# A change to a kernel

A Trainium2 kernel in raw Bass. Each change is traced through the code before it is run; then its result is given, and at the end why.

## The inputs

From the reference program:

~~~python
kernel_name = 'mk_prb_d1_jaxref_r8_1775c2'
~~~

The reference program's inputs, by name, type and shape:

~~~text
L0_attn_hidden_states: float32 [8, 256, 128]
L0_attn_Wq: float32 [128, 128]
L0_attn_Wf: float32 [128, 128]
L0_attn_Wi: float32 [128, 128]
L0_attn_g_weight: float32 [128]
L0_attn_Wo: float32 [128, 128]
L0_ffn_centroids: float32 [8, 128]
L0_ffn_Wp: float32 [128, 128]
L0_ffn_bp: float32 [128]
L0_ffn_W1: float32 [8, 128, 512]
L0_ffn_b1: float32 [8, 512]
L0_ffn_W2: float32 [8, 512, 128]
L0_ffn_b2: float32 [8, 128]
~~~

## The kernel

This version passes the check below. Parts that the changes do not touch are left out, as marked.

~~~python
from contextlib import ExitStack
import numpy as np
import concourse.bass as bass
from concourse import mybir
F32 = mybir.dt.float32
F32R = mybir.dt.float32r
I32 = mybir.dt.int32
U32 = mybir.dt.uint32
ALU = mybir.AluOpType
ACT = mybir.ActivationFunctionType
AX = mybir.AxisListType
P = 128
def gla_and_routed_experts(
    nc: bass.Bass,
    x_in: bass.AP,
    wq_in: bass.AP,
    wf_in: bass.AP,
    wi_in: bass.AP,
    gw_in: bass.AP,
    wo_in: bass.AP,
    cent_in: bass.AP,
    wp_in: bass.AP,
# ... lines 23 to 28 left out
):
    BATCH, T, D = x_in.shape
    H = 8
    DK = D // H
    E, _, F = w1_in.shape
    N = BATCH * T
    NB = N // P
    GB = 2
    G = BATCH // GB
    GT = GB * T
    BPG = GT // P
    TOPK = 2
    TILES = (N * TOPK + E * (P - 1)) // P
    FC = F // P
    RING = 4
    BANK = 512
    TP = T + 2
    LN_EPS = RMS_EPS = 1e-5
    MAX_NORM, BALL_EPS, NORM_CAP = 0.95, 1e-7, 0.99
    ARG_MIN = float(np.float32(1.0) + np.float32(BALL_EPS))
    FAR = 1e30
    RSQRT_GUESS = float(0x5F3759DF)
    NEWTON = 3
    RMS_STEPS = 3 + 3 * NEWTON
    QUERIES_AT = 3
    DIFFERENCES_AT = (1, 4, 7)
    ROUTING_EACH = 2
    RANK_AT = 9
    ON_POOL = (9, 11, 13)
    WARM = 20
    QSCALE = float(DK) ** -0.5
    assert D == P and GB == 2 and GT == BANK and F == BANK and TILES == 39 and DK * H == D
    ROWS_OUT = TOPK * N
    xs_dram = nc.dram_tensor("rows_by_expert", (TILES * P, D + 1), F32).ap()
    ys_dram = nc.dram_tensor("expert_rows_out", (ROWS_OUT, D), F32).ap()
    with ExitStack() as ctx:
        def sb(name, shape, dt=F32):
            return ctx.enter_context(nc.sbuf_tensor(name, shape, dt))
        def sem(name):
            return ctx.enter_context(nc.semaphore(name))
        pair = [ctx.enter_context(nc.psum_tensor(f"pair{i}", [P, GB, BANK], F32)) for i in range(2)]
        bank = [pair[i // 2][:, i % 2, :] for i in range(4)]
        bank += [ctx.enter_context(nc.psum_tensor(f"bank{i}", [P, BANK], F32)) for i in range(4, 8)]
        x_sb = sb("x_sb", [P, NB, D])
        xn = sb("xn", [P, NB, D + 1])
        xn_t = sb("xn_t", [P, G, GT])
        acc = x_sb
        stats = sb("stats", [P, NB, 6])
# ... lines 77 to 79 left out
        halves = sb("halves", [P, NB])
        wq = sb("wq", [P, D])
        wf = sb("wf", [P, D])
        wi = sb("wi", [P, D])
        wp = sb("wp", [P, D])
        wo = sb("wo", [P, D])
        gwo = sb("gwo", [P, D])
        gw = sb("gw", [P, 1])
        bp = sb("bp", [P, 1])
        w1 = sb("w1", [P, E, F])
        w2 = sb("w2", [P, E, FC * D])
        b1_rows = sb("b1_rows", [E * FC, P])
        b1 = sb("b1", [P, E, FC])
        b2 = sb("b2", [P, E, D])
        ident = sb("ident", [P, P])
        ones = sb("ones", [P, P])
        before = sb("before", [P, P])
        head_ones = sb("head_ones", [P, D])
        spread = sb("spread", [P, DK, D], F32R)
        gather = sb("gather", [P, DK, D])
        no_rows = sb("no_rows", [P, D + 1])
        iota_e = sb("iota_e", [P, E])
        iota_e8 = sb("iota_e8", [P, E])
        tile_row = sb("tile_row", [1, TILES])
        not_first = sb("not_first", [P, E, NB])
        q_t = sb("q_t", [P, G, GT])
        gate = sb("gate", [P, BATCH, TP])
        v_t = sb("v_t", [P, BATCH, TP + 1])
        dv_f = sb("dv_f", [P, 2, GB, TP])
        dv_hi = sb("dv_hi", [P, BATCH, TP], F32R)
        dv_lo = sb("dv_lo", [P, BATCH, TP], F32R)
        sig_q = sb("sig_q", [P, 2, GT])
        state = sb("state", [P, 4, GB, TP])
        qstate = sb("qstate", [P, 2, GT])
        q_v = sb("q_v", [P, GT])
        o_t = sb("o_t", [P, GT])
        o_sq = sb("o_sq", [P, GT])
        norm2 = sb("norm2", [P, BPG])
        rms = sb("rms", [P, 3, BPG])
        xp_t = sb("xp_t", [P, 2, GT])
        xp_sq = sb("xp_sq", [P, NB, D])
        xnorm = sb("xnorm", [P, NB])
        cent = sb("cent", [E, D])
        cent_sq = sb("cent_sq", [E, D])
        cent_p = sb("cent_p", [E, D])
        cent_s = sb("cent_s", [E, 4])
        cp_t = sb("cp_t", [P, E])
# ... lines 127 to 151 left out
        xs_t = [sb(f"xs_t{i}", [P, P]) for i in range(2)]
        hg = [xn_t[:, i, :] for i in range(RING)]
        hb = [sb(f"hb{i}", [P, F]) for i in range(2)]
        yb = [sb(f"yb{i}", [P, D]) for i in range(RING)]
        y_rows = sb("y_rows", [P, TOPK, NB, D])
        spread_f = y_rows[:, 0, :, :]
        s_x = [sem(f"s_x{g}") for g in range(G)]
        s_wproj = sem("s_wproj")
        s_wexp = sem("s_wexp")
        s_wo = sem("s_wo")
        s_cent = sem("s_cent")
        s_const = sem("s_const")
        s_zero = sem("s_zero")
        s_zfill = sem("s_zfill")
# ... lines 166 to 170 left out
        s_fp = sem("s_fp")
        s_ip = sem("s_ip")
        s_qp = sem("s_qp")
# ... lines 174 to 176 left out
        s_rp = sem("s_rp")
        s_gate = sem("s_gate")
        s_v = sem("s_v")
        s_sigq = sem("s_sigq")
        s_q = sem("s_q")
        s_dvf = sem("s_dvf")
        s_dvh = sem("s_dvh")
        s_dvl = sem("s_dvl")
        s_gwo = sem("s_gwo")
        s_cp = sem("s_cp")
        s_cpt = sem("s_cpt")
        s_cpe = sem("s_cpe")
        s_route = sem("s_route")
        s_rank = sem("s_rank")
        s_pos = sem("s_pos")
        s_ended = sem("s_ended")
# ... lines 193 to 199 left out
        s_red = sem("s_red")
        s_qsum = sem("s_qsum")
        s_qv = sem("s_qv")
        s_ot = sem("s_ot")
# ... lines 204 to 231 left out
        LAG = 3
        ROUNDS = (TILES - LAG) // RING
        assert ROUNDS * RING + LAG == TILES
        def multiplied(n):
            if isinstance(n, int) and n < DK:
                if n in ON_POOL:
                    return s_qs_pool, ON_POOL.index(n) + 1
                return s_qs, n + 1 - len([m for m in ON_POOL if m < n])
            return s_qs, n + 1 - len(ON_POOL)
# ... lines 241 to 243 left out
        def _(sp):
            for g in range(G):
                sp.dma_start(x_sb[:, g * BPG:(g + 1) * BPG, :], x_rows[:, g * BPG:(g + 1) * BPG, :]).then_inc(s_x[g], 16)
                if g == 0:
                    sp.dma_start(cent[:], cent_in).then_inc(s_cent, 16)
            sp.dma_start(b1_rows[:], b1_in.rearrange("e (c p) -> (e c) p", p=P)).then_inc(s_b1in, 16)
            sp.wait_ge(s_zero, 1)
            sp.dma_start(xs_dram.rearrange("(n p) d -> p n d", p=P),
                         no_rows[:].unsqueeze(1).to_broadcast([P, TILES, D + 1])).then_inc(s_zfill, 16)
            sp.dma_start(wo[:], wo_in).then_inc(s_wo, 16)
            sp.dma_start(gw[:], gw_in.rearrange("(p o) -> p o", o=1)).then_inc(s_wo, 16)
            sp.dma_start(w1[:], w1_in.rearrange("e d f -> d e f")).then_inc(s_wexp, 16)
# ... lines 256 to 259 left out
            def load_rows(t, u):
                sp.dma_start(xs[u][:], xs_dram[bass.ds(t * P, P), :]).then_inc(s_xs[u], 16)
# ... lines 262 to 277 left out
            for g in range(G):
                for k in range(TOPK):
                    sp.dma_start(y_rows[:, k, g * BPG:(g + 1) * BPG, :], ys_rows[:, k, g * BPG:(g + 1) * BPG, :]).then_inc(s_yg[g], 16)
            def store(first, last):
                sp.dma_start(out_rows[:, first:last, :], acc[:, first:last, :]).then_inc(s_out, 16)
            for g in range(G - 1):
                sp.wait_ge(s_fin, g + 1)
# ... lines 285 to 291 left out
        def _(pool):
            step = [0]
            def link(ins):
                step[0] += 1
                ins.then_inc(s_const, 1)
                pool.wait_ge(s_const, step[0])
            nc.gpsimd.memset(ones[:], 1.0).then_inc(s_const, 1)
            step[0] += 1
            link(nc.gpsimd.memset(ident[:], 0.0))
            link(nc.gpsimd.affine_select(out=ident[:], in_=ident[:], compare_op=ALU.not_equal, fill=1.0,
                                         base=0, pattern=[[-1, P]], channel_multiplier=1))
            link(nc.gpsimd.memset(v_t[:, :, 0:1], 0.0))
            link(nc.gpsimd.memset(v_t[:, :, T + 1:TP + 1], 0.0))
            link(nc.gpsimd.memset(gate[:, :, 0:1], 0.0))
            link(nc.gpsimd.memset(gate[:, :, T + 1:TP], 0.0))
            link(nc.gpsimd.memset(no_rows[:, 0:D], 0.0))
            nc.gpsimd.memset(no_rows[:, D:D + 1].bitcast(I32), ROWS_OUT).then_inc(s_zero, 1)
            link(nc.gpsimd.affine_select(out=before[:], in_=ones[:], compare_op=ALU.is_gt, fill=0.0,
                                         base=0, pattern=[[1, P]], channel_multiplier=-1))
            link(nc.gpsimd.iota(iota_e[:], [[1, E]], base=0, channel_multiplier=0, allow_small_or_imprecise_dtypes=True))
            link(nc.gpsimd.iota(iota_e8[:], [[1, E]], base=E, channel_multiplier=0, allow_small_or_imprecise_dtypes=True))
            link(nc.gpsimd.iota(tile_row[:], [[P, TILES]], base=0, channel_multiplier=0, allow_small_or_imprecise_dtypes=True))
            link(nc.gpsimd.memset(not_first[:], 1.0))
            link(nc.gpsimd.memset(not_first[:, :, 0], 0.0))
            ho = head_ones[:].rearrange("p (h d) -> p h d", h=H)
            link(nc.gpsimd.affine_select(out=ho, in_=ones[:].rearrange("p (h d) -> p h d", h=H), compare_op=ALU.is_ge,
                                         fill=0.0, base=0, pattern=[[-DK, H], [0, DK]], channel_multiplier=1))
            link(nc.gpsimd.affine_select(out=ho, in_=ho, compare_op=ALU.is_ge,
                                         fill=0.0, base=DK - 1, pattern=[[DK, H], [0, DK]], channel_multiplier=-1))
            link(nc.gpsimd.affine_select(out=gather[:].rearrange("p j (h d) -> p j h d", h=H),
                                         in_=ho.unsqueeze(1).to_broadcast([P, DK, H, DK]),
                                         compare_op=ALU.is_equal, fill=0.0, base=0,
                                         pattern=[[1, DK], [0, H], [-1, DK]], channel_multiplier=0))
            link(nc.gpsimd.memset(spread_f, 0.0))
            link(nc.gpsimd.affine_select(out=spread[:].rearrange("p j (h d) -> p j h d", h=H),
                                         in_=spread_f.rearrange("p j (h d) -> p j h d", h=H),
                                         compare_op=ALU.not_equal, fill=1.0, base=0,
                                         pattern=[[-1, DK], [-DK, H], [0, DK]], channel_multiplier=1))
            def differences(g):
                bs = slice(g * GB, (g + 1) * GB)
                pool.wait_ge(s_v, g + 1)
                nc.gpsimd.tensor_tensor(dv_f[:, g % 2], v_t[:, bs, 0:TP], v_t[:, bs, 1:TP + 1], ALU.subtract).then_inc(s_dvf, 1)
                pool.wait_ge(s_dvf, g + 1)
                pool.wait_ge(s_dvh, g + 1)
                nc.gpsimd.tensor_tensor(dv_lo[:, bs, :], dv_f[:, g % 2], dv_hi[:, bs, :].bitcast(F32), ALU.subtract).then_inc(s_dvl, 1)
            differences(0)
            for j in range(DK):
                if j in ON_POOL:
                    pool.wait_ge(s_q, 1)
                    pool.wait_ge(s_scan, j + 1)
                    pool.wait_ge(s_red, j - 1)
                    nc.gpsimd.tensor_tensor(qstate[:, j % 2].rearrange("p (b t) -> p b t", b=GB), state[:, j % 4, :, 1:T + 1],
                                            q_t[:, 0, :].rearrange("p (b t) -> p b t", b=GB), ALU.mult).then_inc(s_qs_pool, 1)
                if j in DIFFERENCES_AT:
                    differences(DIFFERENCES_AT.index(j) + 1)
            pool.wait_ge(s_xn, G)
            for k in range(TOPK):
                if k > 0:
                    pool.wait_ge(s_sent, 16 * k * NB)
                nc.gpsimd.iota(xn[:, :, D].bitcast(I32), [[P, NB]], base=k * N, channel_multiplier=1).then_inc(s_ids, 1)
                pool.wait_ge(s_ids, k + 1)
                if k == 0:
                    pool.wait_ge(s_pos, 1)
                    pool.wait_ge(s_zfill, 16)
                for n in range(NB):
                    nc.gpsimd.indirect_dma_start(
                        out=xs_dram, out_offset=bass.IndirectOffsetOnAxis(ap=pos[:, k, n:n + 1], axis=0),
                        in_=xn[:, n, :], in_offset=None).then_inc(s_sent, 16)
            pool.wait_ge(s_ended, 1)
            half = E // 2
            while half:
# ... lines 363 to 369 left out
            def return_rows(t, u):
                pool.wait_ge(s_yb, t + 1)
                pool.reg_add(limit, last_row, 0)
                nc.gpsimd.indirect_dma_start(
                    out=ys_dram, out_offset=bass.IndirectOffsetOnAxis(ap=place_y[u][:, 0:1], axis=0),
                    in_=yb[u][:], in_offset=None, bounds_check=pool.snap(limit, min_val=0, max_val=ROWS_OUT - 1), oob_is_err=False).then_inc(s_ys[u], 16)
            with pool.Fori(0, ROUNDS) as i:
                for u in range(RING):
                    return_rows(RING * i + u, u)
            for t in range(RING * ROUNDS, TILES):
                return_rows(t, t % RING)
            pool.wait_ge(s_acc, G - 1)
            for g in range(G):
                ns = slice(g * BPG, (g + 1) * BPG)
                pool.wait_ge(s_ysc, g + 1)
                nc.gpsimd.tensor_tensor(y_rows[:, 0, ns, :], y_rows[:, 0, ns, :], y_rows[:, 1, ns, :], ALU.add).then_inc(s_ysum, 1)
                pool.wait_ge(s_ysum, g + 1)
                nc.gpsimd.tensor_tensor(acc[:, ns, :], acc[:, ns, :], y_rows[:, 0, ns, :], ALU.add).then_inc(s_fin, 1)
        IDENT, EDGES, CONSTS = 3, 7, 19
        TURN_BANK = (0, 1, 2, 3)
        PP_BANK = (6, 4, 6, 4)
        I_F_Q_BANKS = ((3, 4, 5),) + ((6, 6, 6),) * (G - 1)
        @block.scalar
        def _(act):
            act.dma_start(wi[:], wi_in).then_inc(s_wproj, 16)
            act.dma_start(wf[:], wf_in).then_inc(s_wproj, 16)
            act.dma_start(wq[:], wq_in).then_inc(s_wproj, 16)
            act.dma_start(wp[:], wp_in).then_inc(s_wproj, 16)
            act.dma_start(bp[:], bp_in.rearrange("(p o) -> p o", o=1)).then_inc(s_wproj, 16)
            def channel_major(g):
                act.wait_ge(s_xtp, g + 1)
                nc.scalar.copy(xn_t[:, g, :], bank[TURN_BANK[g]][:]).then_inc(s_xnt, 1)
            def routing_projection(g):
                act.wait_ge(s_wproj, 16 * 5)
                act.wait_ge(s_pp, g + 1)
                if g >= 2:
                    act.wait_ge(s_rp, g - 1)
                nc.scalar.activation(xp_t[:, g % 2], bank[PP_BANK[g]][:], ACT.Identity, bias=bp[:, 0:1]).then_inc(s_xp, 1)
            def token_norms(g):
                act.wait_ge(s_xpt, g + 1)
                for j in range(BPG):
                    n = g * BPG + j
                    last = nc.scalar.activation(xp_sq[:, n, :], bank[5][:, j * D:(j + 1) * D], ACT.Square, accum_out=xnorm[:, n:n + 1])
                last.then_inc(s_xnorm, 1)
            def attention_projections(g):
                bs = slice(g * GB, (g + 1) * GB)
                b_i, b_f, b_q = I_F_Q_BANKS[g]
                act.wait_ge(s_ip, g + 1)
                if g == 0:
                    act.wait_ge(s_const, EDGES)
                nc.scalar.copy(v_t[:, bs, 1:T + 1], bank[b_i][:].rearrange("p (b t) -> p b t", b=GB)).then_inc(s_v, 1)
                act.wait_ge(s_fp, g + 1)
                nc.scalar.activation(gate[:, bs, 1:T + 1], bank[b_f][:].rearrange("p (b t) -> p b t", b=GB),
                                     ACT.Sigmoid).then_inc(s_gate, 1)
                act.wait_ge(s_dvf, g + 1)
                nc.scalar.copy(dv_hi[:, bs, :], dv_f[:, g % 2]).then_inc(s_dvh, 1)
                act.wait_ge(s_qp, g + 1)
                if g >= 2:
                    act.wait_ge(s_q, g - 1)
                nc.scalar.activation(sig_q[:, g % 2], bank[b_q][:], ACT.Sigmoid).then_inc(s_sigq, 1)
            channel_major(0)
            attention_projections(0)
            routing_projection(0)
            channel_major(1)
            channel_major(2)
            routing_projection(1)
            token_norms(0)
            channel_major(3)
            routing_projection(2)
            token_norms(1)
            routing_projection(3)
            token_norms(2)
            token_norms(3)
            act.wait_ge(s_wo, 32)
            nc.scalar.activation(gwo[:], wo[:], ACT.Copy, scale=gw[:, 0:1]).then_inc(s_gwo, 1)
            def attention(g):
                act.wait_ge(s_turned, g + 1)
                for j in range(BPG):
                    last = nc.scalar.activation(o_sq[:, j * D:(j + 1) * D], bank[6][:, j * D:(j + 1) * D], ACT.Square,
                                                accum_out=norm2[:, j:j + 1])
                last.then_inc(s_ms, 1)
            def turn(s, u):
                act.wait_ge(s_tr, s + 1)
                nc.scalar.copy(xs_t[u % 2][:], bank[5 - u % 2][:, 0:P]).then_inc(s_xst, 1)
            def gelu(t, u):
                act.wait_ge(s_hb, t + 1)
                nc.scalar.activation(hg[u], hb[u % 2][:], ACT.Gelu).then_inc(s_hg, 1)
            for g in range(1, G):
                attention_projections(g)
            with act.Fori(1, G - 1) as g:
                attention(g - 1)
            turn(0, 0)
            turn(1, 1)
            gelu(0, 0)
            act.wait_ge(s_l1, 1)
            turn(2, 2)
            attention(G - 2)
            gelu(1, 1)
            def steps(i):
                for u in range(RING):
                    s = RING * i + LAG + u
                    act.wait_ge(s_l1, s - 1)
                    turn(s, (LAG + u) % RING)
                    if not isinstance(s, int) or s > 4:
                        act.wait_ge(s_l2, s - 4)
                    gelu(s - 1, (LAG + u - 1) % RING)
            steps(0)
            with act.Fori(1, ROUNDS) as i:
                steps(i)
            act.wait_ge(s_l2, TILES - 4)
            gelu(TILES - 1, (TILES - 1) % RING)
            for g in range(G):
                act.wait_ge(s_yg[g], 16 * TOPK)
                for k in range(TOPK):
                    for n in range(g * BPG, (g + 1) * BPG):
# ... lines 485 to 488 left out
        def _(pe):
            pe.wait_ge(s_const, 1)
            for _ in range(WARM):
                nc.tensor.matmul(bank[5][:, 0:P], ones[:], ones[:], start=True, stop=True)
            pe.wait_ge(s_const, IDENT)
            def turn_group(g):
                pe.wait_ge(s_xn, g + 1)
                for j in range(BPG):
                    last = nc.tensor.transpose(bank[TURN_BANK[g]][:, j * P:(j + 1) * P], xn[:, g * BPG + j, 0:D], ident[:])
                last.then_inc(s_xtp, 1)
            def distances(g):
                pe.wait_ge(s_xp, g + 1)
                if g == 0:
                    pe.wait_ge(s_q, 1)
                else:
                    pe.wait_ge(s_xnorm, g)
# ... lines 505 to 507 left out
                for j in range(BPG):
                    c = (g * BPG + j) * E
                    last = nc.tensor.matmul(bank[7][:, c:c + E], xp_t[:, g % 2, j * P:(j + 1) * P], cp_t[:], start=True, stop=True)
                last.then_inc(s_rp, 1)
            turn_group(0)
            pe.wait_ge(s_cp, 1)
            nc.tensor.transpose(bank[7][:, 0:E], cent_p[:], ident[0:E, 0:E]).then_inc(s_cpe, 1)
            pe.wait_ge(s_cpt, 1)
            nc.tensor.matmul(bank[7][:, E:2 * E], ones[:], cp_sq[:], start=True, stop=True).then_inc(s_cpe, 1)
            pe.wait_ge(s_b1in, 16)
            nc.tensor.transpose(bank[7][:, 2 * E:2 * E + E * FC], b1_rows[:], ident[0:E * FC, 0:E * FC]).then_inc(s_b1t, 1)
            pe.wait_ge(s_wproj, 16 * 5)
            pe.wait_ge(s_xnt, 1)
            for w, b, done in zip((wi, wf, wq), I_F_Q_BANKS[0], (s_ip, s_fp, s_qp)):
                nc.tensor.matmul(bank[b][:], w[:], xn_t[:, 0, :], start=True, stop=True).then_inc(done, 1)
            def routing_product(g):
                pe.wait_ge(s_xnt, g + 1)
                nc.tensor.matmul(bank[PP_BANK[g]][:], wp[:], xn_t[:, g, :], start=True, stop=True).then_inc(s_pp, 1)
            routing_product(0)
            turn_group(1)
            turn_group(2)
            pe.wait_ge(s_v, 1)
            routing_product(1)
            pe.wait_ge(s_b1, 1)
            distances(0)
            pe.wait_ge(s_gate, 1)
            turn_group(3)
            routing_product(2)
            distances(1)
            routing_product(3)
            def projections():
                for g in range(1, G):
                    for w, b, done, used, n in zip((wi, wf, wq), I_F_Q_BANKS[g], (s_ip, s_fp, s_qp), (s_q, s_v, s_gate), (g, g + 1, g + 1)):
                        pe.wait_ge(used, n)
                        nc.tensor.matmul(bank[b][:], w[:], xn_t[:, g, :], start=True, stop=True).then_inc(done, 1)
                        yield
            def ranks():
                pe.wait_ge(s_route, 1)
                pe.wait_ge(s_qv, 1)
                chosen = r_big[9][:].rearrange("p n e -> p (n e)")
                nc.tensor.matmul(bank[5][:, 0:NB * E], before[:], chosen, start=True, stop=True)
                nc.tensor.matmul(bank[5][:, NB * E:2 * NB * E], ones[:], chosen, start=True, stop=True).then_inc(s_rank, 1)
            def spread_v(g, j, done=s_vb):
                for b in range(GB):
                    rows = [d[:, bass.ds(g * GB + b, 1), :].rearrange("p o t -> p (o t)") for d in (dv_hi, dv_lo)]
                    ps = bank[2 * (j % 2) + b][:, BANK - TP:BANK] if b == 0 else bank[2 * (j % 2) + b][:, 0:TP]
                    nc.tensor.matmul(ps, spread[:, j, :], rows[0], start=True, stop=False)
                    last = nc.tensor.matmul(ps, spread[:, j, :], rows[1], start=False, stop=True)
                last.then_inc(done, 1)
            def project():
                for j in range(BPG):
                    last = nc.tensor.transpose(bank[6][:, j * D:(j + 1) * D], o_t[:, j * P:(j + 1) * P], ident[:])
                last.then_inc(s_turned, 1)
                for j in range(BPG):
                    last = nc.tensor.matmul(bank[7][:, j * D:(j + 1) * D], o_t[:, j * P:(j + 1) * P], gwo[:],
                                            start=True, stop=True)
                last.then_inc(s_att, 1)
            later = projections()
            def attention(g, first, last):
                def sum_q():
                    nc.tensor.matmul(bank[5][:], head_ones[:], q_t[:, bass.ds(g, 1), :].rearrange("p o t -> p (o t)"),
                                     start=True, stop=True).then_inc(s_qsum, 1)
                if not first:
                    sum_q()
                for j in range(DK):
                    if j + 3 < DK or not last:
                        if first and j + 3 == DK:
                            pe.wait_ge(s_dvl, G)
                        pe.wait_ge(s_scan, g * DK + j + 2)
                        if j + 3 < DK:
                            spread_v(g, j + 3)
                        else:
                            spread_v(g + 1, j + 3 - DK)
                    pe.wait_ge(*multiplied(g * DK + j))
                    if j == 0 and not first:
                        pe.wait_ge(s_ot, g)
                    nc.tensor.matmul(bank[4][:], gather[:, j, :], qstate[:, j % 2], start=(j == 0),
                                     stop=(j == DK - 1)).then_inc(s_red, 1)
                    if j == 2 and not first and not last:
                        pe.wait_ge(s_ot, g)
                        project()
                    if first and j == 0:
                        pe.wait_ge(s_xnorm, G)
                        sum_q()
                    if first:
                        next(later, None)
                    if j == RANK_AT and first:
                        ranks()
            pe.wait_ge(s_const, CONSTS)
            pe.wait_ge(s_dvl, 1)
            spread_v(0, 0)
# ... lines 599 to 601 left out
            distances(3)
            pe.wait_ge(s_scan, 1)
            spread_v(0, 2)
            attention(0, True, False)
            pe.wait_ge(s_pos, 1)
            pe.wait_ge(s_q, G)
            pe.wait_ge(s_gwo, 1)
            with pe.Fori(1, G - 1) as g:
                attention(g, False, False)
            def turn(s, u):
                nc.tensor.transpose(bank[5 - u % 2][:, 0:P], xs[u][:, 0:D], ident[:]).then_inc(s_tr, 1)
            def layer1(t, u):
                pe.wait_ge(s_xst, t + 1)
                pe.wait_ge(s_w1, t + 1)
                for c in range(FC):
                    last = nc.tensor.matmul(bank[2 + u % 2][:, c * P:(c + 1) * P], w1_now[u % 2][:, c * P:(c + 1) * P],
                                            xs_t[u % 2][:], start=True, stop=True)
                last.then_inc(s_l1, 1)
            def layer2(t, u, e):
                pe.wait_ge(s_hg, t + 1)
                for c in range(FC):
                    last = nc.tensor.matmul(bank[u % 2][:, 0:D], hg[u][:, c * P:(c + 1) * P],
                                            w2[:, bass.ds(e, 1), c * D:(c + 1) * D].rearrange("p o f -> p (o f)"),
                                            start=(c == 0), stop=(c == FC - 1))
                last.then_inc(s_l2, 1)
            def experts(t, n):
                regs = [pe.alloc_register(f"expert_{k}_{next(serial)}") for k in range(n)]
                pe.load(regs, own[0:1, bass.ds(t, n)])
                return [pe.snap(r, min_val=0, max_val=E - 1) for r in regs]
# ... lines 631 to 633 left out
            turn(0, 0)
            pe.wait_ge(s_ot, G - 1)
            pe.wait_ge(s_xs[1], 16)
            turn(1, 1)
# ... lines 638 to 669 left out
            attention(G - 1, False, True)
            pe.wait_ge(s_ot, G)
            project()
        @block.vector
        def _(dve):
            chain = [0]
            def link(ins):
                chain[0] += 1
                ins.then_inc(s_dve, 1)
                dve.wait_ge(s_dve, chain[0])
            V = nc.vector
            def rsqrt(y, x, t):
                yield V.tensor_scalar(t.bitcast(I32), x.bitcast(I32), 1, None, ALU.logical_shift_right)
                yield V.tensor_scalar(y.bitcast(I32), t.bitcast(I32), -1.0, RSQRT_GUESS, ALU.mult, ALU.add)
                for _ in range(NEWTON):
                    yield V.tensor_tensor(t, y, y, ALU.mult)
                    yield V.scalar_tensor_tensor(out=t, in0=t, scalar=-0.5, in1=x, op0=ALU.mult, op1=ALU.mult)
                    yield V.scalar_tensor_tensor(out=y, in0=t, scalar=1.5, in1=y, op0=ALU.add, op1=ALU.mult)
            def layernorm(first, last, between):
                for g in range(first, last):
                    dve.wait_ge(s_x[g], 16)
# ... lines 691 to 709 left out
            def settled(ins):
                chain[0] += 1
                ins.then_inc(s_dve, 1)
                return chain[0]
# ... lines 714 to 748 left out
            def queries(g):
                dve.wait_ge(s_sigq, g + 1)
                V.scalar_tensor_tensor(out=q_t[:, g, :], in0=bank[I_F_Q_BANKS[g][2]][:], scalar=QSCALE, in1=sig_q[:, g % 2],
                                       op0=ALU.mult, op1=ALU.mult).then_inc(s_q, 1)
            fill = centroids()
            layernorm(0, 1, fill)
# ... lines 755 to 758 left out
            def tok(i):
                return r_tok[i][:].unsqueeze(2).to_broadcast([P, NB, E])
            def exp(a):
                return a[:].unsqueeze(1).to_broadcast([P, NB, E])
# ... lines 763 to 874 left out
            def places(hot):
# ... lines 876 to 889 left out
                SH = P.bit_length() - 1
# ... lines 891 to 919 left out
                V.tensor_tensor(own_f[:], pad_f[0:1, 1, :].unsqueeze(1).to_broadcast([1, TILES, E]),
                                tile_row[:].unsqueeze(2).to_broadcast([1, TILES, E]), ALU.is_le).then_inc(s_ended, 1)
            def scans(g, j):
                n = g * DK + j
                dve.wait_ge(s_vb, n + 1)
                if not isinstance(n, int) or n >= 4:
                    dve.wait_ge(*multiplied(n - 4))
                V.tensor_tensor_scan(state[:, j % 4].rearrange("p b t -> p (b t)"),
                                     gate[:, bass.ds(g * GB, GB), :].rearrange("p b t -> p (b t)"),
                                     pair[j % 2][:].rearrange("p b t -> p (b t)")[:, BANK - TP:BANK + TP], 0.0, ALU.mult, ALU.add).then_inc(s_scan, 1)
            def times_q(g, j):
                n = g * DK + j
                dve.wait_ge(s_scan, n + 1)
                if not isinstance(n, int) or n >= 2:
                    dve.wait_ge(s_red, n - 1)
                V.tensor_tensor(qstate[:, j % 2].rearrange("p (b t) -> p b t", b=GB), state[:, j % 4, :, 1:T + 1],
                                q_t[:, bass.ds(g, 1), :].rearrange("p o (b t) -> p (o b) t", b=GB),
                                ALU.mult).then_inc(s_qs, 1)
            def finish(g):
                done = RMS_STEPS * g
                dve.wait_ge(s_ms, g + 1)
                V.tensor_scalar(rms[:, 0, :], norm2[:], 1.0 / D, RMS_EPS, ALU.mult, ALU.add).then_inc(s_rms, 1)
                yield
                dve.wait_ge(s_rms, done + 1)
                for k, ins in enumerate(rsqrt(rms[:, 1, :], rms[:, 0, :], rms[:, 2, :])):
                    ins.then_inc(s_rms, 1)
                    yield
                    dve.wait_ge(s_rms, done + k + 2)
                dve.wait_ge(s_att, g + 1)
                for j in range(BPG):
                    if j > 0:
                        yield
                    n = bass.ds(g * BPG + j, 1)
                    ins = V.scalar_tensor_tensor(out=acc[:, n, :].rearrange("p o d -> p (o d)"), in0=bank[7][:, j * D:(j + 1) * D],
                                                 scalar=rms[:, 1, j:j + 1], in1=x_sb[:, n, :].rearrange("p o d -> p (o d)"),
                                                 op0=ALU.mult, op1=ALU.add)
                    if isinstance(g, int) and g == G - 1 and j == BPG // 2 - 1:
                        ins.then_inc(s_half, 1)
                ins.then_inc(s_acc, 1)
            def add_up(g):
                dve.wait_ge(s_red, (g + 1) * DK)
                dve.wait_ge(s_qv, g + 1)
                V.tensor_tensor(o_t[:], bank[4][:], q_v[:], ALU.add).then_inc(s_ot, 1)
            def attention(g, first, last, between, start, each):
                for j in range(DK):
                    if j + 1 < DK:
                        scans(g, j + 1)
                    elif not last:
                        if first:
                            dve.wait_ge(s_gate, G)
                        scans(g + 1, 0)
                    if j == 0 and not first and not last:
                        add_up(g - 1)
                    if j >= start:
                        for _ in range(each):
                            next(between, None)
                    if not first or j not in ON_POOL:
                        times_q(g, j)
                    if first and j % 3 == 0 and QUERIES_AT <= j < QUERIES_AT + 3 * (G - 1):
                        queries((j - QUERIES_AT) // 3 + 1)
                    if j >= start:
                        for _ in range(each):
                            next(between, None)
                    if j == 1:
                        if not first:
                            dve.wait_ge(s_ot, g)
                        dve.wait_ge(s_qsum, g + 1)
                        V.tensor_tensor(q_v[:].rearrange("p (b t) -> p b t", b=GB), bank[5][:].rearrange("p (b t) -> p b t", b=GB),
                                        v_t[:, bass.ds(g * GB, GB), 2:T + 2], ALU.mult).then_inc(s_qv, 1)
                for _ in between:
                    pass
            dve.wait_ge(s_gate, 1)
            scans(0, 0)
            attention(0, True, False, routing(), 0, ROUTING_EACH)
            dve.wait_ge(*multiplied(ON_POOL[-1]))
            with dve.Fori(1, G - 1) as g:
                attention(g, False, False, finish(g - 1), 4, 1)
            def take_weights(t, u, e):
                V.tensor_copy(w1_now[u % 2][:], w1[:, bass.ds(e, 1), :].rearrange("p o f -> p (o f)")).then_inc(s_w1, 1)
            def take_places(t, u):
                V.tensor_copy(place[u][:], xs[u][:, D:D + 1].bitcast(U32)).then_inc(s_place, 1)
            def bias1(t, u, e):
                dve.wait_ge(s_l1, t + 1)
                V.tensor_tensor(hb[u % 2][:].rearrange("p (c t) -> p c t", c=FC), bank[2 + u % 2][:].rearrange("p (c t) -> p c t", c=FC),
                                b1[:, bass.ds(e, 1), :].rearrange("p o c -> p (o c)").unsqueeze(2).to_broadcast([P, FC, P]),
                                ALU.add).then_inc(s_hb, 1)
            def bias2(t, u, e):
                dve.wait_ge(s_place, t + 1)
                V.tensor_copy(place_y[u][:], place[u][:])
                dve.wait_ge(s_l2, t + 1)
                V.tensor_tensor(yb[u][:], bank[u % 2][:, 0:D], b2[:, bass.ds(e, 1), :].rearrange("p o f -> p (o f)"), ALU.add).then_inc(s_yb, 1)
            def experts(t, n):
                regs = [dve.alloc_register(f"expert_{k}_{next(serial)}") for k in range(n)]
                dve.load(regs, own[0:1, bass.ds(t, n)])
                return [dve.snap(r, min_val=0, max_val=E - 1) for r in regs]
# ... lines 1015 to 1027 left out
            def between(i):
                if isinstance(i, int):
                    next(last_finish, None)
# ... lines 1031 to 1065 left out
_INS = ["L0_attn_hidden_states", "L0_attn_Wq", "L0_attn_Wf", "L0_attn_Wi", "L0_attn_g_weight", "L0_attn_Wo",
        "L0_ffn_centroids", "L0_ffn_Wp", "L0_ffn_bp", "L0_ffn_W1", "L0_ffn_b1", "L0_ffn_W2", "L0_ffn_b2"]
def kernel(**inputs):
# ... lines 1069 to 1074 left out
    for name in _INS:
        a = _np.ascontiguousarray(inputs[name])
        arrays[f"in_{name}_dram"] = a
        args.append(nc.dram_tensor(f"in_{name}_dram", a.shape, _mybir.dt.from_np(a.dtype), kind="ExternalInput").ap())
    shape = inputs["L0_attn_hidden_states"].shape
    args.append(nc.dram_tensor("out_0_dram", shape, _mybir.dt.float32, kind="ExternalOutput").ap())
# ... lines 1081 to 1084 left out
~~~

## The check

Each version is built for the chip and then run in the instruction-level simulator with its race detector on. The run must end, and the outputs must be finite and agree with the reference within bounds. A version can fail by a data race, a semaphore race, a deadlock, NaN or inf, wrong values, a read of memory that it has not written, or a refusal by the build. The simulator fills memory that was never written with NaN and refuses most reads of bytes that still belong to an earlier tile. The race detector takes semaphore waits and drains, with what follows from them, as order. Queue order serves between TensorE's matmuls and transposes, except in the row-tile case below; on another engine it does not order a compute instruction's write after an earlier compute instruction's read, whatever the distance. It also counts as data races, when nothing orders them, two engines on one PSUM bank and 32-partition quadrant, reads included; two matmuls from different row tiles of one tiling mode into one bank and quadrant; and two Pool instructions in which different Q7 cores both read or both write the same 16 partitions, the cores being counted from each operand's start partition. A wait on an engine's compute instruction covers its earlier compute instructions. Most reads of SBUF or PSUM bytes last written under another tensor's name are refused, padding included.

## Change 1, to the kernel above

~~~diff
--- before.py
+++ after.py
@@ -49,6 +49,8 @@
     FAR = 1e30
     RSQRT_GUESS = float(0x5F3759DF)
     NEWTON = 3
+    QUAD = 4
+    QUADS = DK // QUAD
     RMS_STEPS = 3 + 3 * NEWTON
     QUERIES_AT = 3
     DIFFERENCES_AT = (1, 4, 7)
@@ -84,6 +86,7 @@
         wp = sb("wp", [P, D])
         wo = sb("wo", [P, D])
         gwo = sb("gwo", [P, D])
+        gwo_q = wo
         gw = sb("gw", [P, 1])
         bp = sb("bp", [P, 1])
         w1 = sb("w1", [P, E, F])
@@ -96,7 +99,8 @@
         before = sb("before", [P, P])
         head_ones = sb("head_ones", [P, D])
         spread = sb("spread", [P, DK, D], F32R)
-        gather = sb("gather", [P, DK, D])
+        head_of = sb("head_of", [P, H])
+        gather = sb("gather", [P, QUADS, QUAD * H])
         no_rows = sb("no_rows", [P, D + 1])
         iota_e = sb("iota_e", [P, E])
         iota_e8 = sb("iota_e8", [P, E])
@@ -110,14 +114,16 @@
         dv_lo = sb("dv_lo", [P, BATCH, TP], F32R)
         sig_q = sb("sig_q", [P, 2, GT])
         state = sb("state", [P, 4, GB, TP])
-        qstate = sb("qstate", [P, 2, GT])
+        qstate = sb("qstate", [P, 2 * QUAD, GT])
         q_v = sb("q_v", [P, GT])
         o_t = sb("o_t", [P, GT])
         o_sq = sb("o_sq", [P, GT])
         norm2 = sb("norm2", [P, BPG])
         rms = sb("rms", [P, 3, BPG])
         xp_t = sb("xp_t", [P, 2, GT])
-        xp_sq = sb("xp_sq", [P, NB, D])
+        xp_sq = sb("xp_sq", [P, BPG, D])
+        wi_q = sb("wi_q", [P, D])
+        turn_q = sb("turn_q", [P, P])
         xnorm = sb("xnorm", [P, NB])
         cent = sb("cent", [E, D])
         cent_sq = sb("cent_sq", [E, D])
@@ -155,6 +161,8 @@
         yb = [sb(f"yb{i}", [P, D]) for i in range(RING)]
         y_rows = sb("y_rows", [P, TOPK, NB, D])
         spread_f = y_rows[:, 0, :, :]
+        def by_quad(a):
+            return a.rearrange("p (h q c) -> p c q h", h=H, c=QUAD)
         s_x = [sem(f"s_x{g}") for g in range(G)]
         s_wproj = sem("s_wproj")
         s_wexp = sem("s_wexp")
@@ -183,6 +191,8 @@
         s_dvh = sem("s_dvh")
         s_dvl = sem("s_dvl")
         s_gwo = sem("s_gwo")
+        s_gwp = sem("s_gwp")
+        s_wiq = sem("s_wiq")
         s_cp = sem("s_cp")
         s_cpt = sem("s_cpt")
         s_cpe = sem("s_cpe")
@@ -313,20 +323,22 @@
             link(nc.gpsimd.iota(tile_row[:], [[P, TILES]], base=0, channel_multiplier=0, allow_small_or_imprecise_dtypes=True))
             link(nc.gpsimd.memset(not_first[:], 1.0))
             link(nc.gpsimd.memset(not_first[:, :, 0], 0.0))
-            ho = head_ones[:].rearrange("p (h d) -> p h d", h=H)
-            link(nc.gpsimd.affine_select(out=ho, in_=ones[:].rearrange("p (h d) -> p h d", h=H), compare_op=ALU.is_ge,
-                                         fill=0.0, base=0, pattern=[[-DK, H], [0, DK]], channel_multiplier=1))
-            link(nc.gpsimd.affine_select(out=ho, in_=ho, compare_op=ALU.is_ge,
-                                         fill=0.0, base=DK - 1, pattern=[[DK, H], [0, DK]], channel_multiplier=-1))
-            link(nc.gpsimd.affine_select(out=gather[:].rearrange("p j (h d) -> p j h d", h=H),
-                                         in_=ho.unsqueeze(1).to_broadcast([P, DK, H, DK]),
-                                         compare_op=ALU.is_equal, fill=0.0, base=0,
-                                         pattern=[[1, DK], [0, H], [-1, DK]], channel_multiplier=0))
+            link(nc.gpsimd.affine_select(out=head_of[:], in_=ones[:, 0:H], compare_op=ALU.is_ge,
+                                         fill=0.0, base=0, pattern=[[-DK, H]], channel_multiplier=1))
+            link(nc.gpsimd.affine_select(out=head_of[:], in_=head_of[:], compare_op=ALU.is_ge,
+                                         fill=0.0, base=DK - 1, pattern=[[DK, H]], channel_multiplier=-1))
+            link(nc.gpsimd.tensor_copy(head_ones[:].rearrange("p (r h) -> p r h", h=H),
+                                       head_of[:].unsqueeze(1).to_broadcast([P, DK, H])))
+            link(nc.gpsimd.memset(gather[:], 0.0))
+            for q in range(QUADS):
+                link(nc.gpsimd.tensor_copy(gather[:, q, q * H:(q + 1) * H], head_of[:]))
             link(nc.gpsimd.memset(spread_f, 0.0))
-            link(nc.gpsimd.affine_select(out=spread[:].rearrange("p j (h d) -> p j h d", h=H),
-                                         in_=spread_f.rearrange("p j (h d) -> p j h d", h=H),
-                                         compare_op=ALU.not_equal, fill=1.0, base=0,
-                                         pattern=[[-1, DK], [-DK, H], [0, DK]], channel_multiplier=1))
+            for q in range(QUADS):
+                js = slice(q * QUAD, (q + 1) * QUAD)
+                link(nc.gpsimd.affine_select(out=spread[:, js, :].rearrange("p c (h k) -> p c h k", h=H),
+                                             in_=spread_f[:, js, :].rearrange("p c (h k) -> p c h k", h=H),
+                                             compare_op=ALU.not_equal, fill=1.0, base=-q * H,
+                                             pattern=[[-QUADS * H, QUAD], [-1, H], [0, DK]], channel_multiplier=1))
             def differences(g):
                 bs = slice(g * GB, (g + 1) * GB)
                 pool.wait_ge(s_v, g + 1)
@@ -339,8 +351,8 @@
                 if j in ON_POOL:
                     pool.wait_ge(s_q, 1)
                     pool.wait_ge(s_scan, j + 1)
-                    pool.wait_ge(s_red, j - 1)
-                    nc.gpsimd.tensor_tensor(qstate[:, j % 2].rearrange("p (b t) -> p b t", b=GB), state[:, j % 4, :, 1:T + 1],
+                    pool.wait_ge(s_red, j // QUAD - 1)
+                    nc.gpsimd.tensor_tensor(qstate[:, j % (2 * QUAD)].rearrange("p (b t) -> p b t", b=GB), state[:, j % 4, :, 1:T + 1],
                                             q_t[:, 0, :].rearrange("p (b t) -> p b t", b=GB), ALU.mult).then_inc(s_qs_pool, 1)
                 if j in DIFFERENCES_AT:
                     differences(DIFFERENCES_AT.index(j) + 1)
@@ -385,7 +397,7 @@
                 nc.gpsimd.tensor_tensor(y_rows[:, 0, ns, :], y_rows[:, 0, ns, :], y_rows[:, 1, ns, :], ALU.add).then_inc(s_ysum, 1)
                 pool.wait_ge(s_ysum, g + 1)
                 nc.gpsimd.tensor_tensor(acc[:, ns, :], acc[:, ns, :], y_rows[:, 0, ns, :], ALU.add).then_inc(s_fin, 1)
-        IDENT, EDGES, CONSTS = 3, 7, 19
+        IDENT, EDGES, CONSTS = 3, 7, 27
         TURN_BANK = (0, 1, 2, 3)
         PP_BANK = (6, 4, 6, 4)
         I_F_Q_BANKS = ((3, 4, 5),) + ((6, 6, 6),) * (G - 1)
@@ -409,7 +421,7 @@
                 act.wait_ge(s_xpt, g + 1)
                 for j in range(BPG):
                     n = g * BPG + j
-                    last = nc.scalar.activation(xp_sq[:, n, :], bank[5][:, j * D:(j + 1) * D], ACT.Square, accum_out=xnorm[:, n:n + 1])
+                    last = nc.scalar.activation(xp_sq[:, j, :], bank[5][:, j * D:(j + 1) * D], ACT.Square, accum_out=xnorm[:, n:n + 1])
                 last.then_inc(s_xnorm, 1)
             def attention_projections(g):
                 bs = slice(g * GB, (g + 1) * GB)
@@ -427,6 +439,12 @@
                 if g >= 2:
                     act.wait_ge(s_q, g - 1)
                 nc.scalar.activation(sig_q[:, g % 2], bank[b_q][:], ACT.Sigmoid).then_inc(s_sigq, 1)
+            def in_quads(a):
+                return a.rearrange("p (c q h) -> p c q h", c=QUAD, h=H)
+            act.wait_ge(s_wproj, 16 * 5)
+            nc.scalar.copy(in_quads(wi_q[:]), by_quad(wi[:])).then_inc(s_wiq, 1)
+            act.wait_ge(s_const, IDENT)
+            nc.scalar.copy(in_quads(turn_q[:]), by_quad(ident[:])).then_inc(s_wiq, 1)
             channel_major(0)
             attention_projections(0)
             routing_projection(0)
@@ -442,6 +460,8 @@
             token_norms(3)
             act.wait_ge(s_wo, 32)
             nc.scalar.activation(gwo[:], wo[:], ACT.Copy, scale=gw[:, 0:1]).then_inc(s_gwo, 1)
+            act.wait_ge(s_gwp, 1)
+            nc.scalar.copy(gwo_q[:], bank[6][:, 0:D]).then_inc(s_gwo, 1)
             def attention(g):
                 act.wait_ge(s_turned, g + 1)
                 for j in range(BPG):
@@ -518,7 +538,8 @@
             nc.tensor.transpose(bank[7][:, 2 * E:2 * E + E * FC], b1_rows[:], ident[0:E * FC, 0:E * FC]).then_inc(s_b1t, 1)
             pe.wait_ge(s_wproj, 16 * 5)
             pe.wait_ge(s_xnt, 1)
-            for w, b, done in zip((wi, wf, wq), I_F_Q_BANKS[0], (s_ip, s_fp, s_qp)):
+            pe.wait_ge(s_wiq, 1)
+            for w, b, done in zip((wi_q, wf, wq), I_F_Q_BANKS[0], (s_ip, s_fp, s_qp)):
                 nc.tensor.matmul(bank[b][:], w[:], xn_t[:, 0, :], start=True, stop=True).then_inc(done, 1)
             def routing_product(g):
                 pe.wait_ge(s_xnt, g + 1)
@@ -537,7 +558,7 @@
             routing_product(3)
             def projections():
                 for g in range(1, G):
-                    for w, b, done, used, n in zip((wi, wf, wq), I_F_Q_BANKS[g], (s_ip, s_fp, s_qp), (s_q, s_v, s_gate), (g, g + 1, g + 1)):
+                    for w, b, done, used, n in zip((wi_q, wf, wq), I_F_Q_BANKS[g], (s_ip, s_fp, s_qp), (s_q, s_v, s_gate), (g, g + 1, g + 1)):
                         pe.wait_ge(used, n)
                         nc.tensor.matmul(bank[b][:], w[:], xn_t[:, g, :], start=True, stop=True).then_inc(done, 1)
                         yield
@@ -559,9 +580,19 @@
                     last = nc.tensor.transpose(bank[6][:, j * D:(j + 1) * D], o_t[:, j * P:(j + 1) * P], ident[:])
                 last.then_inc(s_turned, 1)
                 for j in range(BPG):
-                    last = nc.tensor.matmul(bank[7][:, j * D:(j + 1) * D], o_t[:, j * P:(j + 1) * P], gwo[:],
+                    last = nc.tensor.matmul(bank[7][:, j * D:(j + 1) * D], o_t[:, j * P:(j + 1) * P], gwo_q[:],
                                             start=True, stop=True)
                 last.then_inc(s_att, 1)
+            def gather_quad(g, q, first):
+                for c in range(QUAD):
+                    pe.wait_ge(*multiplied(g * DK + q * QUAD + c))
+                if q == 0 and not first:
+                    pe.wait_ge(s_ot, g)
+                for c in range(QUAD):
+                    j = q * QUAD + c
+                    last = nc.tensor.matmul(bank[4][32 * c:32 * (c + 1), :], gather[:, q, :], qstate[:, j % (2 * QUAD)],
+                                            start=(q == 0), stop=(q == QUADS - 1), tile_position=(0, 32 * c))
+                last.then_inc(s_red, 1)
             later = projections()
             def attention(g, first, last):
                 def sum_q():
@@ -578,11 +609,8 @@
                             spread_v(g, j + 3)
                         else:
                             spread_v(g + 1, j + 3 - DK)
-                    pe.wait_ge(*multiplied(g * DK + j))
-                    if j == 0 and not first:
-                        pe.wait_ge(s_ot, g)
-                    nc.tensor.matmul(bank[4][:], gather[:, j, :], qstate[:, j % 2], start=(j == 0),
-                                     stop=(j == DK - 1)).then_inc(s_red, 1)
+                    if j % QUAD == QUAD - 1:
+                        gather_quad(g, j // QUAD, first)
                     if j == 2 and not first and not last:
                         pe.wait_ge(s_ot, g)
                         project()
@@ -605,7 +633,10 @@
             attention(0, True, False)
             pe.wait_ge(s_pos, 1)
             pe.wait_ge(s_q, G)
+            pe.wait_ge(s_wiq, 2)
             pe.wait_ge(s_gwo, 1)
+            nc.tensor.matmul(bank[6][:, 0:D], turn_q[:], gwo[:], start=True, stop=True).then_inc(s_gwp, 1)
+            pe.wait_ge(s_gwo, 2)
             with pe.Fori(1, G - 1) as g:
                 attention(g, False, False)
             def turn(s, u):
@@ -930,9 +961,9 @@
             def times_q(g, j):
                 n = g * DK + j
                 dve.wait_ge(s_scan, n + 1)
-                if not isinstance(n, int) or n >= 2:
-                    dve.wait_ge(s_red, n - 1)
-                V.tensor_tensor(qstate[:, j % 2].rearrange("p (b t) -> p b t", b=GB), state[:, j % 4, :, 1:T + 1],
+                if not isinstance(n, int) or n >= 2 * QUAD:
+                    dve.wait_ge(s_red, g * QUADS + j // QUAD - 1)
+                V.tensor_tensor(qstate[:, j % (2 * QUAD)].rearrange("p (b t) -> p b t", b=GB), state[:, j % 4, :, 1:T + 1],
                                 q_t[:, bass.ds(g, 1), :].rearrange("p o (b t) -> p (o b) t", b=GB),
                                 ALU.mult).then_inc(s_qs, 1)
             def finish(g):
@@ -957,7 +988,7 @@
                         ins.then_inc(s_half, 1)
                 ins.then_inc(s_acc, 1)
             def add_up(g):
-                dve.wait_ge(s_red, (g + 1) * DK)
+                dve.wait_ge(s_red, (g + 1) * QUADS)
                 dve.wait_ge(s_qv, g + 1)
                 V.tensor_tensor(o_t[:], bank[4][:], q_v[:], ALU.add).then_inc(s_ot, 1)
             def attention(g, first, last, between, start, each):
~~~

### Trace

1. The diff, in order (DK=16, H=8, D=128, so QUADS=4; G=4, NB=16).
 - `QUAD = 4`, `QUADS = DK // QUAD`.
 - `gwo_q = wo`, a second Python name for the tensor `wo`.
 - `head_of` [P,8] is added; `gather` goes from [P,16,128] to [P,4,32].
 - `qstate` goes from 2 to 8 slots of 512; `xp_sq` from 16 to 4 blocks; `wi_q` and `turn_q` are added, [P,128] each.
 - `by_quad`; semaphores `s_gwp` and `s_wiq`.
 - Pool constants: `head_of`, `head_ones`, `gather` and `spread` are rebuilt; CONSTS becomes 27.
 - Pool multiply: slot `j % 8`, wait `s_red >= j // QUAD - 1`.
 - ACT: `xp_sq[:, j, :]`; two permuting copies at the start; after `gwo`, a wait on `s_gwp` and a copy from bank 6 into `gwo_q`.
 - PE: `wi_q` replaces `wi`; `gather_quad` writes quadrants of bank 4; `project` uses `gwo_q`; a new matmul into bank 6 between waits on `s_gwo`.
 - DVE: `times_q` and `add_up` count `s_red` in quads.

2. Space. `gather` drops 7680 bytes a partition, `xp_sq` drops 6144, `qstate` adds 12288, and `wi_q`, `turn_q`, `head_of` add 512+512+32. The net is -480 bytes, so space is no concern.

3. Constant count. `ones` 1, `ident` 2 and 3, `v_t` 4 and 5, `gate` 6 and 7, `no_rows` 8, `before` 9, iotas 10 to 12, `not_first` 13 and 14. New: `head_of` 15 and 16, `head_ones` 17, the `gather` memset 18, four copies 19 to 22, `spread_f` 23, four selects 24 to 27. `CONSTS` = 27 fits, and IDENT and EDGES keep their places. Each of the new ones is followed by Pool's own wait through `link`, so the in-place `head_of` select is ordered.

4. Is the permutation coherent? `by_quad` splits column h*16+q*4+c, and `in_quads` places it at 32c+8q+h. `v_t` partitions therefore hold that order. `spread` fills 1.0 where p - 8q - 32c - h = 0, which is the row of channel h*16+(4q+c), for j=4q+c. For j=0, h=0 this is row 0; for j=6 (q=1, c=2), h=3 it is row 75; for j=15, h=7 it is row 127. `head_ones` column r*8+h selects head h, and (32c+8q+h) mod 8 = h. `gather[:, q, 8q+h]` sends head h to row 8q+h of quadrant c, zeros elsewhere, accumulated over q. `o_t` thus has the same order as `v_t`. `turn_q[p,m]` is 1 where p is the channel of m, so turn_q.T @ gwo permutes the rows of `gwo` to match. The mean square does not depend on channel order. The values are consistent.

5. New reads at the start. ACT waits `s_wproj` 80 before copying `wi`, and `s_const >= IDENT` before copying `ident`. PE waits `s_wiq >= 1` before `wi_q`. Those reads have their writers.

6. `xp_sq` reuse: can `token_norms(1)` overwrite what `token_norms(0)` is still writing? The later one waits `s_xpt >= 2`, and PE's `distances(1)` starts with `pe.wait_ge(s_xnorm, g)`, g=1, signalled by the last square of group 0. The transposes that raise `s_xpt` are in omitted lines of `distances`; no finding rests on them.

7. `qstate` slots. DVE j=8 reuses slot 0 of j=0 and waits `s_red >= 1`, the end of quad 0. Pool j=9 and j=11 wait for 1, j=13 for 2 (slot 5, last read in quad 1). With g=1, j=0 the wait is `4+0-1 = 3`, and slot 0 was last read in quad 2 of group 0, the third increment. `add_up(0)` waits 4. These counts agree.

8. Bank 4. For each column quadrant the group begins with `start=(q == 0)`. The Trainium skill's page on PSUM makes the zero region the bank by the quadrants written, so starting quadrant 1 does not clear quadrant 0. The four tiles share row position 0, so they are column tiles, not different row tiles. Output partition 32c matches `tile_position=(0, 32 * c)`.

9. `gwo_q = wo`: does the copy overwrite `wo` while the `gwo` activation still reads it? ACT waits `s_gwp`, raised by a PE matmul that follows `pe.wait_ge(s_gwo, 1)`, raised by that activation. The chain orders the write. The remaining question is when PE can reach that matmul.

10. ACT program order around the new wait: `token_norms(3)`, `act.wait_ge(s_wo, 32)`, the `gwo` activation, `act.wait_ge(s_gwp, 1)`, the `gwo_q` copy, and only later `for g in range(1, G): attention_projections(g)`. At the wait ACT has run only `attention_projections(0)`: `s_v`=1, `s_gate`=1, `s_sigq`=1, `s_dvh`=1.

11. PE program order before the `s_gwp` matmul: `attention(0, True, False)`, then `pe.wait_ge(s_pos, 1)`, `pe.wait_ge(s_q, G)`, `pe.wait_ge(s_wiq, 2)`, `pe.wait_ge(s_gwo, 1)`. Inside `attention(0)` each trip calls `next(later, None)`.
 - j=0: the generator has g=1, `wi_q`, waits `s_q >= 1` (met by `queries(0)`, on which `distances(0)` already waited), writes bank 6 and raises `s_ip` to 2.
 - j=1: the generator has `wf`, with `pe.wait_ge(s_v, 2)`.

 The second increment of `s_v` is the copy in ACT's `attention_projections(1)`, the only printed incrementer. ACT is held in step 10.

12. Could ACT pass `s_gwp` another way? Its one printed increment is `.then_inc(s_gwp, 1)` on the matmul after `attention(0)`. PE cannot get past j=1 without `s_v` 2. Even without the generator, `pe.wait_ge(s_dvl, G)` at j=13 needs Pool `differences(3)`, which waits `s_v >= 4`; and `pe.wait_ge(s_q, G)` needs `queries(3)`, which waits `s_sigq >= 4`. All come from the ACT code behind the wait. The cycle is closed on every schedule: ACT waits for PE's matmul, PE waits for ACT's projection of group 1.

13. Did the old kernel have this wait? The removed and kept lines show ACT going from the `gwo` activation straight on to the projections, with no wait on PE after `attention(0)`. The cycle is new.

14. Can another fault appear before the stop? `gather_quad(0, 0, True)` is first reached at j=3, after the block at j=1, so it never executes. The constants, the two copies and the `wi_q` matmuls that do execute were ordered in steps 3 and 5. The new operands are ordinary: ACT reads three free dimensions, and Pool touches SBUF only. Nothing printed gives ground for a build refusal over shapes.

15. Weighing: the permutation, slots and counts hold, but `act.wait_ge(s_gwp, 1)` stands ahead of `attention_projections(1)`, which PE needs before it can issue the matmul that raises `s_gwp`. This is certain, independent of timing, and met during the first attention group. The forecast is a deadlock, with ACT at `s_gwp` and PE at `s_v >= 2`.

Verdict before the run: it deadlocks (chance of passing: 2 in 100).

### Result

The version deadlocked.

~~~text
DeadlockException: Deadlock detected!
simulate(): machine quiescent with 41 timeline(s) still parked — deadlock:
  core 0 I-1985: parked on SemWait { wait: SyncWait { sync_type: semaphore, id: 125, ant_name: Some("s_sigq"), wait_mode: sem_ge_imm, wait_value: Some(2), wait_reg: None }, receive_overhead_ns: 7 }
  core 0 I-231: parked on SemWait { wait: SyncWait { sync_type: semaphore, id: 124, ant_name: Some("s_v"), wait_mode: sem_ge_imm, wait_value: Some(2), wait_reg: None }, receive_overhead_ns: 35 }
  core 0 I-506: parked on SemWait { wait: SyncWait { sync_type: semaphore, id: 131, ant_name: Some("s_gwp"), wait_mode: sem_ge_imm, wait_value: Some(1), wait_reg: None }, receive_overhead_ns: 8 }
[cut]
~~~

## Trying a fix

Steps 10 to 12 found this cycle: `s_gwp` parked at 1 is ACT's early wait, and the `s_v` and `s_sigq` waits at 2 need `attention_projections(1)` behind it. The wait and `gwo_q` copy must follow all projections, yet precede ACT's `attention` loop.

~~~diff
--- before.py
+++ after.py
@@ -461,6 +461,4 @@
             act.wait_ge(s_wo, 32)
             nc.scalar.activation(gwo[:], wo[:], ACT.Copy, scale=gw[:, 0:1]).then_inc(s_gwo, 1)
-            act.wait_ge(s_gwp, 1)
-            nc.scalar.copy(gwo_q[:], bank[6][:, 0:D]).then_inc(s_gwo, 1)
             def attention(g):
                 act.wait_ge(s_turned, g + 1)
@@ -477,4 +475,6 @@
             for g in range(1, G):
                 attention_projections(g)
+            act.wait_ge(s_gwp, 1)
+            nc.scalar.copy(gwo_q[:], bank[6][:, 0:D]).then_inc(s_gwo, 1)
             with act.Fori(1, G - 1) as g:
                 attention(g - 1)
~~~

ACT now serves every projection before it waits, so PE can finish `attention(0)` and raise `s_gwp`. `s_q >= G` frees bank 6, and `s_gwo >= 2` holds `project` until the copy is done. Counts and space stay unchanged. The remaining risk is what the deadlock hid: the column-tiled `gather_quad`, never executed before, its `s_red` counts in the later groups, and left-out lines. The printed orders agree, so passing is likely. Chance of passing: 86 in 100.

The patched version passed the check.

The run confirms the moved wait and copy, and that `gather_quad` with its `s_red` counts passes once it executes; the patched version was not run on a chip. The patch cures the fault: ACT issues every projection before waiting for `s_gwp`. It adds no semaphore and keeps the whole change; only the early place of the `gwo_q` copy is given up. The printed code shows no second place to mend.

## Why change 1 failed

The rule that decides the case comes from the code's semaphores: an engine's in-order stream must not wait for a signal whose producer needs work that stands later in that stream. Before the change, ACT went from the `gwo` activation to the projections with no wait for a signal that PE raises only after `attention(0)`. A chip would hang too (not run): the Trainium skill's page on hangs lists unsatisfiable semaphore waits as a cause.

The trace in hindsight. The forecast was right, and by the true cause; steps 10 to 12 decided it and hold.

One side claim is false. Step 6 says `distances(1)` "starts with `pe.wait_ge(s_xnorm, g)`", but its first wait is `pe.wait_ge(s_xp, g + 1)`, and the `s_xnorm` wait follows. That step also rested on left-out lines, which it named, although it said that no finding rests on them.

The counts rechecked hold: -480 bytes, 27 constants, `s_red` wait 3 at g=1, j=0. The failing run stopped before `gather_quad`. Steps 7 and 8 describe slots and bank 4 tiles that also stand in the patched version, where the check accepted them.

To carry over. When a change inserts a wait on another engine into an in-order stream, list what that stream issues after the wait, and check that the signalling engine does not need any of it before it can signal.
